# A change to a kernel

A Trainium2 kernel in raw Bass. Each change is traced through the code before it is run; then its result is given, and at the end why.

## The inputs

From the reference program:

~~~python
kernel_name = 'mk_metaformer_d4_conv_nchw96_r4_1760fa'
~~~

The reference program's inputs, by name, type and shape:

~~~text
x: float32 [16, 24, 56, 56]
L0_conv_w_qkv: float32 [24, 288]
L0_conv_pos_emb: float32 [169, 3]
L0_conv_w_out: float32 [96, 24]
L0_conv_b_out: float32 [24]
L0_ffn_W1: float32 [96, 24]
L0_ffn_b1: float32 [96]
L0_ffn_W2: float32 [24, 96]
L0_ffn_b2: float32 [24]
L1_conv_in_proj_w: float32 [96, 24]
L1_conv_conv2d_w: float32 [48, 1, 3, 3]
L1_conv_m_in_proj_w: float32 [96, 48]
L1_conv_m_conv1d_w: float32 [48, 1, 3]
L1_conv_m_conv1d_b: float32 [48]
L1_conv_m_x_proj_w: float32 [35, 48]
L1_conv_m_dt_proj_w: float32 [48, 3]
L1_conv_m_dt_proj_b: float32 [48]
L1_conv_m_A_log: float32 [48, 16]
L1_conv_m_D: float32 [48]
L1_conv_m_out_proj_w: float32 [48, 48]
L1_conv_out_proj_w: float32 [24, 48]
L1_ffn_W1: float32 [96, 24]
L1_ffn_b1: float32 [96]
L1_ffn_W2: float32 [24, 96]
L1_ffn_b2: float32 [24]
L2_conv_xw: float32 [64, 24]
L2_conv_xb: float32 [64]
L2_conv_bcw: float32 [128, 24]
L2_conv_bcb: float32 [128]
L2_conv_dw: float32 [64, 24]
L2_conv_db: float32 [64]
L2_conv_yw: float32 [64, 64]
L2_conv_yb: float32 [64]
L2_conv_mw: float32 [64, 256]
L2_conv_mb: float32 [64]
L2_conv_gw: float32 [64, 256]
L2_conv_gb: float32 [64]
L2_conv_ow: float32 [24, 64]
L2_conv_ob: float32 [24]
L2_ffn_W1: float32 [96, 24]
L2_ffn_b1: float32 [96]
L2_ffn_W2: float32 [24, 96]
L2_ffn_b2: float32 [24]
L3_conv_W_is: float32 [96, 24, 1, 3]
L3_conv_b_is: float32 [96]
L3_conv_W_ss: float32 [96, 24, 3]
L3_conv_b_ss: float32 [96]
L3_ffn_W1: float32 [96, 24]
L3_ffn_b1: float32 [96]
L3_ffn_W2: float32 [24, 96]
L3_ffn_b2: float32 [24]
~~~

## The kernel

This version passes the check below. Parts that the changes do not touch are left out, as marked.

~~~python
from contextlib import ExitStack
import numpy as np
import concourse.bass as bass
from concourse import mybir
F32 = mybir.dt.float32
BF16 = mybir.dt.bfloat16
F16 = mybir.dt.float16
E5M2 = mybir.dt.float8e5
U8 = mybir.dt.uint8
ALU = mybir.AluOpType
ACT = mybir.ActivationFunctionType
AX = mybir.AxisListType
P = 128
IMAGES = 16
C = 24
SIDE = 56
PIXELS = SIDE * SIDE
G = 4
J = IMAGES // G
ROWS = 7
N = ROWS * SIDE
K = PIXELS // N
CHUNKS = J * K
PAD = SIDE + 2
PADDED = PAD * PAD + 4
NP_ = ROWS * PAD
HID = 4 * C
BANK = 512
def reached(eng, sem, value):
    if isinstance(value, int) and value <= 0:
        return
    eng.wait_ge(sem, value)
class Buffers:
    def __init__(self, nc, ctx, tag):
        self.nc, self.ctx, self.tag = nc, ctx, tag
    def sbuf(self, name, shape, dt=F32):
        return self.ctx.enter_context(self.nc.sbuf_tensor(f"{self.tag}_{name}", shape, dt))
    def psum(self, name, shape, dt=F32):
        return self.ctx.enter_context(self.nc.psum_tensor(f"{self.tag}_{name}", shape, dt))
    def sem(self, name):
        return self.ctx.enter_context(self.nc.semaphore(f"{self.tag}_{name}"))
def load_exp_and_ln(nc):
    nc.scalar.add_instruction(mybir.InstLoadActFuncSet(
        name=nc.get_next_instruction_name(), act_func_set_id=EXP_AND_LN))
EXP_AND_LN = 6
def group_rows(tile, g):
    return tile[32 * g:32 * g + C]
class FeedForwardState:
    BLOCK = ["added", "centred", "squared", "varied", "logged", "scaled", "quantized", "hidden",
             "hidden16", "rectified", "hidden8", "summed", "summed16", "biased", "updated"]
    NORM = ["centred", "squared", "varied", "logged", "scaled", "normed"]
    def __init__(self, buf):
        self.mixed_in = [buf.sem(f"mixed_in{p}") for p in range(UNROLL)]
        self.stored = [buf.sem(f"stored{p}") for p in range(2)]
        self.ff = {n: buf.sem("ff_" + n) for n in self.BLOCK}
        self.ln = {n: buf.sem("ln_" + n) for n in self.NORM}
        self.weights_in = buf.sem("weights_in")
        self.prepared = buf.sem("prepared")
UNROLL = 4
AHEAD = 6
def feed_forward_phase(nc, x, mixed_dram, normed_dram, out_dram, w, st, layer):
    with ExitStack() as ctx:
        buf = Buffers(nc, ctx, f"f{layer + 1}")
        has_ff = layer >= 0
        last = layer == LAYERS - 1
        fb = max(layer, 0) * CHUNKS
        nb = (layer + 1) * CHUNKS
        centre = buf.sbuf("centre", [P, P])
        average = buf.sbuf("average", [P, P])
        w1f = buf.sbuf("w1f", [P, G, HID])
        w2f = buf.sbuf("w2f", [HID, G, P])
        w1 = buf.sbuf("w1", [P, G, HID], E5M2)
        w2 = buf.sbuf("w2", [HID, G, P], E5M2)
        b1f = buf.sbuf("b1f", [HID, 1])
        b2f = buf.sbuf("b2f", [P, 1])
        b1q = buf.sbuf("b1q", [HID, 1], E5M2)
        b2q = buf.sbuf("b2q", [P, 1], E5M2)
        b1 = buf.sbuf("b1", [HID, 1])
        b2 = buf.sbuf("b2", [P, 1])
        eps_t = buf.sbuf("eps_t", [P, 1])
        eps_c = buf.sbuf("eps_c", [P, 1])
        gate = buf.sbuf("gate", [P, 4])
        gate_bf = buf.sbuf("gate_bf", [P, P], BF16)
        zeros = buf.sbuf("zeros", [P, PAD + 4])
        mixed = [buf.sbuf(f"mixed{p}", [P, N]) for p in range(UNROLL)]
        squares = {s: buf.sbuf(f"squares_{s}", [P, N]) for s in ("ff", "ln")}
        logvar = {s: buf.sbuf(f"logvar_{s}", [P, N]) for s in ("ff", "ln")}
        rstd = {s: buf.sbuf(f"rstd_{s}", [P, N]) for s in ("ff", "ln")}
        xq = buf.sbuf("xq", [P, N], E5M2)
        h16 = buf.sbuf("h16", [HID, G, N], F16)
        hr = buf.sbuf("hr", [HID, G, N], F16)
        h8 = [buf.sbuf(f"h8{p}", [HID, G, N], E5M2) for p in range(2)]
        y16 = buf.sbuf("y16", [P, N], F16)
# ... lines 94 to 102 stand in the diff
        preps = 13 if has_ff else 7
        prep0 = 7 + layer * 13 if has_ff else 0
        def slots(eng, slot):
            def active(s):
                return [stage >= 0 and 0 <= s - stage < CHUNKS for stage in range(4)]
            for s in range(3):
                slot(s, 0, s, active(s))
            with eng.Fori(0, CHUNKS // UNROLL - 1) as t:
                for i in range(3, 3 + UNROLL):
# ... lines 112 to 117 stand in the diff
            @block.sync
            def _(sp):
                sp.dma_start(centre[:], w["centre"]).then_inc(st.weights_in, 16)
                sp.dma_start(average[:], w["average"]).then_inc(st.weights_in, 16)
                if has_ff:
                    sp.dma_start(w1f[:], w["ff_w1"][layer]).then_inc(st.weights_in, 16)
                    sp.dma_start(w2f[:], w["ff_w2"][layer]).then_inc(st.weights_in, 16)
                    sp.dma_start(b1f[:], w["ff_b1"][layer]).then_inc(st.weights_in, 16)
                    sp.dma_start(b2f[:], w["ff_b2"][layer]).then_inc(st.weights_in, 16)
                else:
                    sp.wait_ge(st.prepared, preps)
                    for g in range(G):
                        sp.dma_start(group_rows(x, g).rearrange("c (j n) -> c j n", j=J),
                                     w["x"].rearrange("(g j) c n -> g c j n", g=G)[g]).then_inc(
                                         st.weights_in, 16)
                    rows = normed_dram.rearrange("b c n -> (b c) n").rearrange(
                        "(i r) n -> i r n", i=3)
                    R = rows.shape[1]
                    for i in range(3):
                        sp.dma_start(rows[i, :, 0:PAD], zeros[0:R, 0:PAD]).then_inc(
                            st.weights_in, 16)
                        sp.dma_start(rows[i, :, (SIDE + 1) * PAD:PADDED], zeros[0:R, 0:PAD + 4]
                                     ).then_inc(st.weights_in, 16)
                sp.wait_ge(st.prepared, prep0 + preps)
                def load(c, b):
                    reached(sp, ff["added"], c - UNROLL + 1 + fb)
                    for g in range(G):
                        sp.dma_start(group_rows(mixed[b], g), mixed_dram[c + g * CHUNKS]
                                     ).then_inc(st.mixed_in[b], 16)
                def store(c, j, k, p):
                    if last:
                        sp.wait_ge(ff["updated"], c + 1 + fb)
                        for g in range(G):
                            sp.dma_start(dram_rows(out_dram, j, g, k * N, N),
                                         group_rows(x, g)[:, bass.ds(c * N, N)]
                                         ).then_inc(st.stored[p], 16)
                    else:
                        sp.wait_ge(ln["normed"], c + 1 + nb)
                        for g in range(G):
                            sp.dma_start(dram_rows(normed_dram, j, g, k * NP_ + PAD, NP_),
                                         group_rows(staged[p], g).rearrange("c r q -> c (r q)")
                                         ).then_inc(st.stored[p], 16)
                if has_ff:
                    for c in range(AHEAD):
                        load(c, c % UNROLL)
                if J > 1:
                    with sp.Fori(0, J - 1) as j:
                        with sp.Fori(0, K // UNROLL) as t:
                            for u in range(UNROLL):
                                c = j * K + t * UNROLL + u
                                store(c, j, t * UNROLL + u, u % 2)
                                if has_ff:
                                    load(c + AHEAD, (u + AHEAD) % UNROLL)
                for k in range(K):
                    c = (J - 1) * K + k
                    store(c, J - 1, k, k % 2)
                    if has_ff and c + AHEAD < CHUNKS:
                        load(c + AHEAD, (k + AHEAD) % UNROLL)
                for p in range(2):
                    sp.wait_ge(st.stored[p], G * 16 * (CHUNKS // 2) * (layer + 2))
                sp.wait_ge(st.weights_in, all_loads)
            @block.vector
            def _(dve):
                dve.memset(eps_t[:], 1e-5).then_inc(st.prepared, 1)
                dve.memset(eps_c[:], 1e-6).then_inc(st.prepared, 1)
                dve.memset(zeros[:], 0.0).then_inc(st.prepared, 1)
                dve.memset(staged[0][:], 0.0).then_inc(st.prepared, 1)
                dve.memset(staged[1][:], 0.0).then_inc(st.prepared, 1)
                dve.memset(gate_bf[:], 0.0).then_inc(st.prepared, 1)
                if has_ff:
                    for b in range(UNROLL):
                        dve.memset(mixed[b][:], 0.0)
                    dve.memset(gate[:], 0.0).then_inc(st.prepared, 2)
                    dve.wait_ge(st.weights_in, all_loads)
                    dve.tensor_copy(w1[:], w1f[:], saturate=False).then_inc(st.prepared, 1)
                    dve.tensor_copy(w2[:], w2f[:], saturate=False).then_inc(st.prepared, 1)
                    dve.tensor_copy(b1q[:], b1f[:], saturate=False).then_inc(st.prepared, 1)
                    dve.tensor_copy(b2q[:], b2f[:], saturate=False).then_inc(st.prepared, 1)
                    dve.wait_ge(st.prepared, prep0 + 12)
                    dve.tensor_copy(b1[:], b1q[:])
                    dve.tensor_copy(b2[:], b2q[:]).then_inc(st.prepared, 1)
                    dve.wait_ge(st.prepared, prep0 + 13)
                else:
                    dve.memset(x[:], 0.0).then_inc(st.prepared, 1)
                def quantize(c):
                    dve.wait_ge(ff["scaled"], c + 1 + fb)
                    reached(dve, ff["hidden"], (c + fb) * 2)
                    dve.memset(gate[:, 0:1], 0.0)
                    dve.tensor_tensor(xq[:], xc["ff"][:, 0:N], rstd["ff"][:], ALU.mult,
                                      saturate=False).then_inc(ff["quantized"], 1)
                def rectify(c, a):
                    dve.wait_ge(ff["hidden16"], (c + fb) * 2 + (a + 1))
                    reached(dve, ff["hidden8"], c + fb)
                    dve.tensor_scalar(hr[:, 2 * a:2 * a + 2, :], h16[:, 2 * a:2 * a + 2, :],
                                      b1[:, 0:1], 0.0, ALU.add, ALU.max
                                      ).then_inc(ff["rectified"], 1)
                def quantize_hidden(c, p):
                    dve.wait_ge(ff["rectified"], (c + fb + 1) * 2)
                    reached(dve, ff["summed"], c - 1 + fb)
                    dve.memset(gate[:, 1:2], 0.0)
                    dve.tensor_copy(h8[p][:], hr[:], saturate=False).then_inc(ff["hidden8"], 1)
                def add_mixed(c, turn, u):
                    dve.wait_ge(st.mixed_in[u], (turn + (layer * (CHUNKS // UNROLL) + 1)) * G * 16)
                    dve.tensor_tensor(x[:, bass.ds(c * N, N)], x[:, bass.ds(c * N, N)],
                                      mixed[u][:], ALU.add).then_inc(ff["added"], 1)
                def update(c):
                    dve.wait_ge(ff["biased"], c + 1 + fb)
                    dve.tensor_tensor(x[:, bass.ds(c * N, N)], x[:, bass.ds(c * N, N)],
                                       yb[:], ALU.add).then_inc(ff["updated"], 1)
                def add_bias(c):
                    dve.wait_ge(ff["summed16"], c + 1 + fb)
                    reached(dve, ff["updated"], c + fb)
                    dve.tensor_scalar(yb[:], y16[:], b2[:, 0:1], None,
                                      ALU.add).then_inc(ff["biased"], 1)
                def norm(c, turn, u):
                    dve.wait_ge(ln["scaled"], c + 1 + nb)
                    reached(dve, st.stored[u % 2], (turn * (UNROLL // 2) + (
                        u // 2 + (layer + 1) * (CHUNKS // 2))) * G * 16)
                    dve.tensor_tensor(staged[u % 2][:, :, 1:SIDE + 1],
                                      xc["ln"][:, 0:N].rearrange("c (r q) -> c r q", q=SIDE),
                                      rstd["ln"][:].rearrange("c (r q) -> c r q", q=SIDE),
                                      ALU.mult).then_inc(ln["normed"], 1)
# ... lines 240 to 258 stand in the diff
                load_exp_and_ln(nc)
                act.wait_ge(st.prepared, prep0 + preps)
                def square(s, name, base, c):
                    act.wait_ge(s["centred"], c + 1 + base)
                    act.activation(squares[name][:], xc[name][:, 0:N], ACT.Square
# ... lines 264 to 270 stand in the diff
                    act.activation(rstd[name][:], logvar[name][:], ACT.Exp, scale=-0.5
                                   ).then_inc(s["scaled"], 1)
                def round_hidden(c, a):
                    act.wait_ge(ff["hidden"], (c + fb) * 2 + (a + 1))
                    reached(act, ff["rectified"], (c + fb) * 2 + (a - 1))
                    act.activation(h16[:, 2 * a:2 * a + 2, :], hid[a][0:HID, :, 0:N], ACT.Copy
                                   ).then_inc(ff["hidden16"], 1)
                def round_result(c):
                    act.wait_ge(ff["summed"], c + 1 + fb)
                    reached(act, ff["biased"], c + fb)
# ... lines 281 to 298 stand in the diff
                pe.wait_ge(st.weights_in, all_loads)
                pe.wait_ge(st.prepared, prep0 + preps)
                def subtract_mean(s, name, base, ready, reader, c):
                    if ready is not None:
                        pe.wait_ge(ff[ready], c + 1 + fb)
                    reached(pe, s[reader], c + base)
# ... lines 305 to 312 stand in the diff
                    reached(pe, ff["hidden16"], (c + fb) * 2 + (a - 1))
                    pe.matmul(hid[a][:, 0, 0:2], gate_bf[:], gate_bf[:, 0:2],
                              start=True, stop=True)
                    for i in range(2):
                        mm = pe.matmul(hid[a][0:HID, i, 0:N], w1[:, 2 * a + i, :], xq[:],
                                       start=True, stop=True)
# ... lines 319 to 350 stand in the diff
def program(nc, w, out):
    with ExitStack() as ctx:
        buf = Buffers(nc, ctx, "all")
        x = buf.sbuf("x", [P, J * PIXELS])
        normed = nc.dram_tensor("normed", [IMAGES, C, PADDED], F32, kind="Internal").ap()
        mixed = nc.dram_tensor("mixed", [IMAGES * K, C, N], F32, kind="Internal").ap()
        st = FeedForwardState(buf)
        out_rows = out.rearrange("b c h w -> b c (h w)")
        feed_forward_phase(nc, x, mixed, normed, out_rows, w, st, -1)
        for layer in range(LAYERS):
            MIXERS[layer](nc, w, x, normed, mixed)
            feed_forward_phase(nc, x, mixed, normed, out_rows, w, st, layer)
HEADS = 3
HEAD_DIM = 32
WIN = 7
T = WIN * WIN
TP = 64
WINS = SIDE // WIN
PAIRS = WINS // 2
HT = HEADS * T
def attention_phase(nc, w, x, normed, mixed):
    with ExitStack() as ctx:
        buf = Buffers(nc, ctx, "att")
        chunks = IMAGES * K
        wq = buf.sbuf("wq", [HEAD_DIM, HEADS, C])
        wk = buf.sbuf("wk", [HEAD_DIM, HEADS, C])
        wv = buf.sbuf("wv", [HEAD_DIM, HEADS, C])
        wo = buf.sbuf("wo", [HEAD_DIM, HEADS, C])
        b_out = buf.sbuf("b_out", [C, 1])
        ident = buf.sbuf("ident", [P, P])
        gate = buf.sbuf("gate", [P, 4])
        mkeys = buf.sbuf("mkeys", [P, P])
        nvals = buf.sbuf("nvals", [P, 2, 2 * C])
        rows_in = [buf.sbuf(f"rows_in{p}", [C, ROWS, PAD]) for p in range(2)]
        xw = [buf.sbuf(f"xw{p}", [P, WINS, TP]) for p in range(2)]
        keys = [buf.sbuf(f"keys{p}", [P, WINS, HT]) for p in range(2)]
        vals = [buf.sbuf(f"vals{p}", [P, WINS, 2 * C]) for p in range(2)]
        top = [buf.sbuf(f"top{p}", [P, 2, 6]) for p in range(2)]
        prob = [buf.sbuf(f"prob{p}", [P, PAIRS * HEADS, TP]) for p in range(2)]
        total = [buf.sbuf(f"total{p}", [P, PAIRS * HEADS]) for p in range(2)]
        share = [buf.sbuf(f"share{p}", [P, PAIRS * HEADS]) for p in range(2)]
        pt = [buf.sbuf(f"pt{p}", [P, PAIRS, P]) for p in range(2)]
        pt2 = [buf.sbuf(f"pt2{p}", [P, PAIRS, P]) for p in range(2)]
        result = [buf.sbuf(f"result{p}", [C, ROWS, SIDE]) for p in range(2)]
        ps_keys = buf.psum("ps_keys", [P, BANK])
        ps_vals = buf.psum("ps_vals", [P, BANK])
        ps_scores = buf.psum("ps_scores", [P, 2, BANK])
        ps_t = buf.psum("ps_t", [P, PAIRS, P])
        ps_t2 = buf.psum("ps_t2", [P, PAIRS, P])
        ps_out = buf.psum("ps_out", [P, BANK])
        weights_in = buf.sem("weights_in")
        set_up = buf.sem("set_up")
        folded = buf.sem("folded")
        gated = buf.sem("gated")
        loaded = [buf.sem(f"loaded{p}") for p in range(2)]
        left = [buf.sem(f"left{p}") for p in range(2)]
        windowed, keyed, keys_sb, valued, vals_sb, scored, topped, shifted, exped, summed, \
            shared, normal, turned, pt_sb, pt2_sb, mixed_up, resulted = (
                buf.sem(n) for n in (
                    "windowed", "keyed", "keys_sb", "valued", "vals_sb", "scored", "topped",
                    "shifted", "exped", "summed", "shared", "normal", "turned", "pt_sb", "pt2_sb",
                    "mixed_up", "resulted"))
        def slots(eng, slot):
            slot(0, 0, 0, (True, False, False))
            slot(1, 1, 0, (True, True, False))
            with eng.Fori(0, chunks // 2 - 1) as t:
                for p in range(2):
                    slot(t * 2 + (2 + p), p, t + 1, (True, True, True))
            slot(chunks, 0, chunks // 2, (False, True, True))
            slot(chunks + 1, 1, chunks // 2, (False, False, True))
        with nc.Block() as block:
            @block.sync
            def _(sp):
                for tile, name in ((wq, "att_wq"), (wk, "att_wk"), (wv, "att_wv"), (wo, "att_wo"),
                                   (b_out, "att_b"), (ident, "ident")):
                    sp.dma_start(tile[:], w[name]).then_inc(weights_in, 16)
                sp.wait_ge(set_up, 4)
                for p in range(2):
                    sp.dma_start(xw[p][32:32 + T], w["att_onehot"]).then_inc(weights_in, 16)
                    sp.dma_start(keys[p][32:32 + T], w["att_bias"]).then_inc(weights_in, 16)
                with sp.Fori(0, IMAGES) as b:
                    with sp.Fori(0, K // 2) as t:
                        for p in range(2):
                            sp.wait_ge(windowed, b * K + t * 2)
                            sp.dma_start(
                                rows_in[p][:].rearrange("c r q -> c (r q)"),
                                normed[b, :, bass.ds((t * 2 + p) * NP_ + PAD, NP_)]
# ... lines 438 to 442 left out
            def _(pool):
                pool.wait_ge(weights_in, 10 * 16)
                pool.wait_ge(set_up, 9)
                def windows(c, p, turn):
                    pool.wait_ge(loaded[p], turn * 16 + 16)
                    reached(pool, scored, c - 1)
                    reached(pool, gated, c)
                    pool.tensor_tensor(gate[:, 2:3], gate[:, 0:1], gate[:, 1:2], ALU.add
                                       ).then_inc(gated, 1)
                    src = rows_in[p][:, :, 1:SIDE + 1].rearrange("c r (w s) -> c w r s", w=WINS)
                    dst = xw[p][0:C, :, 0:T].rearrange("c w (r s) -> c w r s", r=WIN)
                    for half in range(2):
                        o = pool.tensor_copy(dst[:, 4 * half:4 * half + 4],
                                             src[:, 4 * half:4 * half + 4])
                    o.then_inc(windowed, 1)
                def normalize(c, p):
                    pool.wait_ge(shared, c + 1)
                    pool.tensor_tensor(prob[p][:, :, 0:T], prob[p][:, :, 0:T],
                                       share[p][:].unsqueeze(2).to_broadcast(
                                           [P, PAIRS * HEADS, T]), ALU.mult).then_inc(normal, 1)
                windows(0, 0, 0)
                windows(1, 1, 0)
                with pool.Fori(0, chunks // 2 - 1) as t:
                    normalize(t * 2, 0)
                    windows(t * 2 + 2, 0, t + 1)
                    normalize(t * 2 + 1, 1)
                    windows(t * 2 + 3, 1, t + 1)
                normalize(chunks - 2, 0)
                normalize(chunks - 1, 1)
            @block.tensor
            def _(pe):
                pe.wait_ge(weights_in, 10 * 16)
                for h in range(HEADS):
                    pe.matmul(ps_keys[0:C, 32 * h:32 * h + C], wk[:, h, :], wq[:, h, :],
                              start=True, stop=True)
                    mm = pe.matmul(ps_vals[0:C, C * h:C * h + C], wv[:, h, :], wo[:, h, :],
                                   start=True, stop=True)
                mm.then_inc(folded, 1)
                def keys_product(c, p):
                    pe.wait_ge(windowed, c + 1)
                    reached(pe, keys_sb, c)
                    pe.matmul(ps_keys[0:96, 0:N], mkeys[:, 0:96], xw[p][:, :, 0:T], start=True,
                              stop=True).then_inc(keyed, 1)
                def values_product(c, p):
                    reached(pe, vals_sb, c)
                    for win in range(WINS):
                        for half in range(2):
                            mm = pe.matmul(ps_vals[64 * half:64 * half + TP,
                                                   win * 2 * C:(win + 1) * 2 * C],
                                           xw[p][:, win, :], nvals[:, half, :],
                                           start=True, stop=True)
                    mm.then_inc(valued, 1)
                def scores(c, p):
                    pe.wait_ge(keys_sb, c + 1)
                    reached(pe, shifted, c)
                    for win in range(WINS):
                        q, half = win // 2, win % 2
                        mm = pe.matmul(ps_scores[64 * half:64 * half + TP, q // 2,
                                                 (q % 2) * HT:(q % 2 + 1) * HT],
                                       xw[p][:, win, :], keys[p][:, win, :], start=True, stop=True)
                    mm.then_inc(scored, 1)
                def turn_probabilities(c, p):
                    pe.wait_ge(normal, c + 1)
                    reached(pe, pt_sb, c)
                    reached(pe, pt2_sb, c)
                    for q in range(PAIRS):
                        pe.transpose(ps_t[:, q, :], prob[p][:, 3 * q:3 * q + 2, :].rearrange(
                            "i h j -> i (h j)"), ident[:])
                        mm = pe.transpose(ps_t2[0:TP, q, :], prob[p][:, 3 * q + 2, :], ident[:])
                    mm.then_inc(turned, 1)
                def weigh_values(c, p):
                    pe.wait_ge(pt_sb, c + 1)
                    pe.wait_ge(pt2_sb, c + 1)
                    reached(pe, resulted, c)
                    for win in range(WINS):
                        q, half = win // 2, win % 2
                        cols = slice(win * T, (win + 1) * T)
                        pe.matmul(ps_out[0:C, cols], vals[p][:, win, 0:C],
                                  pt[p][:, q, 64 * half:64 * half + T], start=True, stop=False)
                        mm = pe.matmul(ps_out[0:C, cols], vals[p][:, win, C:2 * C],
                                       pt2[p][:, q, 64 * half:64 * half + T], start=False,
                                       stop=True)
                    mm.then_inc(mixed_up, 1)
# ... lines 526 to 535 stand in the diff
                pe.wait_ge(set_up, 9)
                slots(pe, slot)
            @block.scalar
            def _(act):
                act.wait_ge(set_up, 9)
                def take_keys(c, p):
                    act.wait_ge(keyed, c + 1)
                    reached(act, scored, c - 1)
                    for h in range(HEADS):
                        o = act.activation(keys[p][0:C, :, h * T:(h + 1) * T],
                                           ps_keys[32 * h:32 * h + C, 0:N].rearrange(
                                               "c (w t) -> c w t", w=WINS), ACT.Copy)
                    o.then_inc(keys_sb, 1)
                def take_values(c, p):
                    act.wait_ge(valued, c + 1)
                    reached(act, mixed_up, c - 1)
                    act.activation(vals[p][:].rearrange("t w c -> t (w c)"),
                                   ps_vals[:, 0:WINS * 2 * C], ACT.Copy).then_inc(vals_sb, 1)
                def exponentials(c, p):
                    act.wait_ge(shifted, c + 1)
                    act.activation(prob[p][:, :, 0:T], prob[p][:, :, 0:T], ACT.Exp
                                   ).then_inc(exped, 1)
                def take_turned(c, p):
                    act.wait_ge(turned, c + 1)
                    reached(act, mixed_up, c - 1)
                    act.activation(pt[p][:], ps_t[:], ACT.Copy).then_inc(pt_sb, 1)
                def store(c, p):
                    act.wait_ge(resulted, c + 1)
                    act.dma_start(mixed[c], result[p][:].rearrange("c r q -> c (r q)")
                                  ).then_inc(left[p], 16)
                def slot(s, p, turn, on):
                    if on[0]:
                        take_keys(s, p)
                        take_values(s, p)
                    if on[1]:
                        take_turned(s - 1, 1 - p)
                    if on[2]:
                        store(s - 2, p)
                    if on[0]:
                        exponentials(s, p)
                slots(act, slot)
            @block.vector
            def _(dve):
                for p in range(2):
                    dve.memset(xw[p][:], 0.0).then_inc(set_up, 1)
                    dve.memset(keys[p][:], 0.0).then_inc(set_up, 1)
                for p in range(2):
                    dve.memset(pt2[p][:], 0.0)
                    dve.memset(prob[p][:], 0.0).then_inc(set_up, 1)
                dve.memset(nvals[:], 0.0).then_inc(set_up, 1)
                dve.memset(gate[:], 0.0)
                dve.memset(mkeys[:], 0.0).then_inc(set_up, 1)
                dve.wait_ge(folded, 1)
                dve.wait_ge(set_up, 8)
                dve.tensor_scalar(
                    mkeys[0:C, 0:96].rearrange("c (h k) -> c h k", h=HEADS)[:, :, 0:C],
                    ps_keys[0:C, 0:96].rearrange("c (h k) -> c h k", h=HEADS)[:, :, 0:C],
                    float(HEAD_DIM) ** -0.5, None, ALU.mult)
                dve.tensor_copy(nvals[0:C, 0, 0:C], ps_vals[0:C, 0:C])
                dve.tensor_copy(nvals[0:C, 0, C:2 * C], ps_vals[0:C, 2 * C:3 * C])
                dve.tensor_copy(nvals[0:C, 1, 0:C], ps_vals[0:C, C:2 * C]).then_inc(set_up, 1)
                def subtract_maximum(c, p):
                    dve.wait_ge(scored, c + 1)
                    s = ps_scores[:, :, 0:2 * HT].rearrange("i b (g j) -> i b g j", j=T)
                    dve.tensor_reduce(top[p][:], s, AX.X, ALU.max).then_inc(topped, 1)
                    dve.wait_ge(topped, c + 1)
                    reached(dve, turned, c - 1)
                    dve.tensor_tensor(
                        prob[p][:, :, 0:T].rearrange("i (b g) j -> i b g j", b=2), s,
                        top[p][:].unsqueeze(3).to_broadcast([P, 2, 6, T]), ALU.subtract
                    ).then_inc(shifted, 1)
                def take_turned(c, p):
                    dve.wait_ge(turned, c + 1)
                    reached(dve, mixed_up, c - 1)
                    dve.tensor_copy(pt2[p][0:TP], ps_t2[0:TP]).then_inc(pt2_sb, 1)
                def sums(c, p):
                    dve.wait_ge(exped, c + 1)
                    dve.tensor_reduce(total[p][:], prob[p][:, :, 0:T], AX.X, ALU.add
                                      ).then_inc(summed, 1)
                    dve.wait_ge(summed, c + 1)
# ... lines 616 to 624 left out
                def slot(s, p, turn, on):
                    if on[1]:
                        sums(s - 1, 1 - p)
                    if on[2]:
                        finish(s - 2, p, turn - 1)
# ... lines 630 to 646 left out
def mamba_phase(nc, w, x, normed, mixed):
    with ExitStack() as ctx:
        buf = Buffers(nc, ctx, "mam")
# ... lines 650 to 716 left out
        ps_g = buf.psum("ps_g", [P, BANK])
        ps_z = buf.psum("ps_z", [P, BANK])
        ps_d = buf.psum("ps_d", [P, BANK])
        ps_dt = [buf.psum(f"ps_dt{i}", [P, BANK]) for i in range(2)]
        ps_u = [buf.psum(f"ps_u{i}", [P, BANK]) for i in range(2)]
        ps_y = buf.psum("ps_y", [P, BANK])
# ... lines 723 to 747 left out
        with nc.Block() as block:
            @block.sync
            def _(sp):
# ... lines 751 to 758 left out
                with sp.Fori(0, IMAGES) as b:
                    with sp.Fori(0, K // 2) as t:
                        for p in range(2):
                            sp.wait_ge(projected, b * K + t * 2)
                            for tap in range(TAPS_A + TAPS_B):
# ... lines 764 to 766 left out
                                sp.dma_start(
                                    tile[C * row:C * row + C].rearrange("c r q -> c (r q)"),
                                    normed[b, :, bass.ds(start, NP_)]).then_inc(taps_in[p], 16)
# ... lines 770 to 773 left out
            def _(pe):
# ... lines 775 to 801 left out
                def repeat_bc(c, p):
                    pe.wait_ge(bcs, c + 1)
                    pe.wait_ge(activated, min(c + 3, chunks) if isinstance(c, int) else c + 3)
                    pe.wait_ge(activated2, min(c + 2, chunks) if isinstance(c, int) else c + 2)
# ... lines 806 to 820 left out
                def gather(c, g):
# ... lines 822 to 825 left out
                    pe.matmul(ps_y[0:D, 0:N], sel_y[:, g, :], hc[g % 2][:], start=(g == 0),
                              stop=(g == GROUPS - 1)).then_inc(gathered, 1)
                def out_inner(c):
                    pe.wait_ge(zed, c + 1)
                    reached(pe, resulted, c)
                    pe.matmul(ps_y[Z0:M2, 0:N], w_mo[:], y_z[:], start=True,
                              stop=True).then_inc(mixed_out, 1)
                def out_outer(c):
                    pe.wait_ge(gated, c + 1)
                    pe.matmul(ps_y[Z0:Z0 + C, 0:N], w_out[:], y_gate[:], start=True,
# ... lines 836 to 870 left out
            def _(act):
# ... lines 872 to 896 left out
                def log(c):
                    load_exp_and_ln(nc)
                    reached(act, dts, c)
                    act.activation(log1[:], ex[:], ACT.Ln, bias=one[0:D, 0:1]
# ... lines 901 to 925 left out
                def store(c, p, n_left):
                    act.wait_ge(finished, c + 1)
                    reached(act, left[p], n_left * 16)
                    act.activation(result[p][:], ps_y[Z0:Z0 + C, 0:N], ACT.Copy
# ... lines 930 to 962 left out
            def _(dve):
# ... lines 964 to 1076 left out
                def skip(c, r):
                    dve.wait_ge(gathered, (c + 1) * GROUPS)
                    dve.scalar_tensor_tensor(y_skip[Z0:M2, :], xz[r][0:D, :], skip_w[:, 0:1],
                                             ps_y[0:D, 0:N], ALU.mult, ALU.add
                                             ).then_inc(skipped, 1)
                def gate_out(c, r):
                    dve.wait_ge(mixed_out, c + 1)
                    dve.tensor_tensor(y_gate[Z0:M2, :], ps_y[Z0:M2, 0:N],
# ... lines 1085 to 1120 left out
            def _(pool):
# ... lines 1122 to 1140 left out
                def times_z(c, r):
                    after = (c + 1) * GROUPS + 2
                    pool.wait_ge(weighed, min(after, chunks * GROUPS) if isinstance(c, int)
# ... lines 1144 to 1165 left out
def four_scan_phase(nc, w, x, normed, mixed):
    with ExitStack() as ctx:
        buf = Buffers(nc, ctx, "scan")
# ... lines 1169 to 1195 left out
        ps_in = [buf.psum(f"ps_in{i}", [P, BANK]) for i in range(4)]
        ps_merged = buf.psum("ps_merged", [P, BANK])
        ps_gate = buf.psum("ps_gate", [P, BANK])
        ps_out = buf.psum("ps_out", [P, BANK])
# ... lines 1200 to 1211 left out
        def stages(eng, slot, tail):
            def stage(f, b, half):
                peeled = b is not None and isinstance(b, int) and b == 0
# ... lines 1215 to 1236 left out
        with nc.Block() as block:
            @block.sync
            def _(sp):
# ... lines 1240 to 1245 left out
                with sp.Fori(0, pairs) as i:
                    with sp.Fori(0, K // 2) as t:
                        for p in range(2):
                            sp.wait_ge(projected, done(i * K + (t * 2 + p) - 2, 4))
                            for image in range(2):
                                sp.dma_start(
                                    xin[p][32 * image:32 * image + C].rearrange(
                                        "c r q -> c (r q)"),
                                    normed[i + image * pairs, :, bass.ds((t * 2 + p) * NP_ + PAD, NP_)]
# ... lines 1255 to 1299 left out
            def _(act):
# ... lines 1301 to 1319 left out
                def slot(f, b, half, t, p, has_tail):
# ... lines 1321 to 1335 left out
                    if f is not None:
                        c = f * K + (t * 2 + p)
                        at = bass.ds((t * 2 + p) * N, N)
                        if not isinstance(f, int) or f > 1:
# ... lines 1340 to 1439 left out
def row_lstm_phase(nc, w, x, normed, mixed):
    with ExitStack() as ctx:
        buf = Buffers(nc, ctx, "lstm")
# ... lines 1443 to 1450 left out
        added = [buf.sbuf(f"added{p}", [P, J, SIDE]) for p in range(2)]
        squashed = [buf.sbuf(f"squashed{p}", [P, J, SIDE]) for p in range(2)]
        ps = [buf.psum(f"ps{p}", [P, GATES, BANK]) for p in range(2)]
# ... lines 1454 to 1464 left out
        with nc.Block() as block:
            @block.sync
            def _(sp):
# ... lines 1468 to 1470 left out
                for g in range(G):
                    for j in range(J):
                        sp.dma_start(group_rows(xs, g)[:, j].rearrange("c y q -> c (y q)"),
                                     normed[j * G + g, :, 0:PAD * PAD]).then_inc(weights_in, 16)
# ... lines 1475 to 1486 left out
            def _(pe):
                pe.wait_ge(zeroed, 2)
                pe.wait_ge(weights_in, 16 * (2 + IMAGES + G))
                def from_input(y, p):
                    if not isinstance(y, int):
# ... lines 1492 to 1499 left out
                def row(y, p, last):
# ... lines 1501 to 1509 left out
                    if not last:
# ... lines 1511 to 1514 left out
            def _(act):
                def row(y, p, last):
# ... lines 1517 to 1531 left out
            def _(dve):
# ... lines 1533 to 1536 left out
                def row(y, p, last):
# ... lines 1538 to 1543 left out
                    dve.tensor_tensor(added[p][:], gates[p][:, 1], new[p][:], ALU.mult
# ... lines 1545 to 1547 left out
                    dve.tensor_tensor(cell[:], kept[p][:], added[p][:], ALU.add
# ... lines 1549 to 1557 left out
def laid_out(a):
# ... lines 1559 to 1563 left out
    w["average"] = inside / f(C)
# ... lines 1565 to 1575 left out
    w.update(ff_w1=ff_w1, ff_w2=ff_w2, ff_b1=ff_b1, ff_b2=ff_b2)
# ... lines 1577 to 1704 left out
~~~

## The check

Each version is built for the chip and then run in the instruction-level simulator with its race detector on. The run must end, and the outputs must be finite and agree with the reference within bounds. A version can fail by a data race, a semaphore race, a deadlock, NaN or inf, wrong values, a read of memory that it has not written, or a refusal by the build. The simulator fills memory that was never written with NaN and refuses most reads of bytes that still belong to an earlier tile.

## Change 1, to the kernel above

~~~diff
--- before.py
+++ after.py
@@ -94,9 +94,10 @@
         yb = buf.sbuf("yb", [P, N], F16)
         staged = [buf.sbuf(f"staged{p}", [P, ROWS, PAD]) for p in range(2)]
         xc = {s: buf.psum(f"xc_{s}", [P, BANK]) for s in ("ff", "ln")}
-        var = buf.psum("var", [P, BANK])
+        var_ff = buf.psum("var_ff", [P, BANK])
         hid = [buf.psum(f"hid{a}", [P, 2, BANK]) for a in range(2)]
         ps_y = buf.psum("ps_y", [P, BANK])
+        var = {"ff": var_ff, "ln": ps_y}
         ff, ln = st.ff, st.ln
         loads_first, loads_ff = (2 + G + 6) * 16, 6 * 16
         all_loads = loads_first + (layer + 1) * loads_ff
@@ -112,6 +113,8 @@
                     slot(t * UNROLL + i, t + i // UNROLL, i % UNROLL, [True] * 4)
             for s in range(CHUNKS - 1, CHUNKS + 3):
                 slot(s, s // UNROLL, s % UNROLL, active(s))
+        def has_next(s):
+            return not isinstance(s, int) or s + 1 < CHUNKS
         def dram_rows(dram, j, g, start, length):
             return dram[j + g * J, :, bass.ds(start, length)]
         with nc.Block() as block:
@@ -240,19 +243,17 @@
                 def slot(s, turn, u, on):
                     if has_ff and on[0]:
                         quantize(s)
-                        if not (isinstance(s, int) and s + 1 == CHUNKS):
-                            add_mixed(s + 1, turn + int(u == UNROLL - 1), (u + 1) % UNROLL)
+                    if has_ff and has_next(s):
+                        add_mixed(s + 1, turn + int(u == UNROLL - 1), (u + 1) % UNROLL)
+                    if has_ff and on[2]:
+                        add_bias(s - 2)
+                        update(s - 2)
                     if has_ff and on[1]:
                         rectify(s - 1, 0)
                         rectify(s - 1, 1)
                         quantize_hidden(s - 1, (u - 1) % 2)
                     if not last and on[3]:
                         norm(s - 3, turn - int(u < 3), (u - 3) % UNROLL)
-                    if has_ff and on[2]:
-                        add_bias(s - 2)
-                        update(s - 2)
-                if has_ff:
-                    add_mixed(0, 0, 0)
                 slots(dve, slot)
             @block.scalar
             def _(act):
@@ -264,7 +265,7 @@
                                    ).then_inc(s["squared"], 1)
                 def inverse_deviation(s, name, base, eps, reader, c):
                     act.wait_ge(s["varied"], c + 1 + base)
-                    act.activation(logvar[name][:], var[:, 0:N], ACT.Ln,
+                    act.activation(logvar[name][:], var[name][:, 0:N], ACT.Ln,
                                    bias=eps[:, 0:1]).then_inc(s["logged"], 1)
                     act.wait_ge(s["logged"], c + 1 + base)
                     reached(act, s[reader], c + base)
@@ -281,18 +282,21 @@
                     act.activation(y16[:], ps_y[:, 0:N], ACT.Copy).then_inc(ff["summed16"], 1)
                 def slot(s, turn, u, on):
                     if has_ff and on[0]:
-                        square(ff, "ff", fb, s)
+                        inverse_deviation(ff, "ff", fb, eps_t, "quantized", s)
+                    if has_ff and on[2]:
+                        round_result(s - 2)
                     if not last and on[3]:
                         square(ln, "ln", nb, s - 3)
-                    if has_ff and on[0]:
-                        inverse_deviation(ff, "ff", fb, eps_t, "quantized", s)
                     if has_ff and on[1]:
                         round_hidden(s - 1, 0)
+                    if has_ff and has_next(s):
+                        square(ff, "ff", fb, s + 1)
+                    if has_ff and on[1]:
                         round_hidden(s - 1, 1)
                     if not last and on[3]:
                         inverse_deviation(ln, "ln", nb, eps_c, "normed", s - 3)
-                    if has_ff and on[2]:
-                        round_result(s - 2)
+                if has_ff:
+                    square(ff, "ff", fb, 0)
                 slots(act, slot)
             @block.tensor
             def _(pe):
@@ -305,8 +309,9 @@
                     pe.matmul(xc[name][:, 0:N], centre[:], x[:, bass.ds(c * N, N)],
                               start=True, stop=True).then_inc(s["centred"], 1)
                 def variance(s, name, base, c):
+                    reached(pe, s["logged"], c + base)
                     pe.wait_ge(s["squared"], c + 1 + base)
-                    pe.matmul(var[:, 0:N], average[:], squares[name][:],
+                    pe.matmul(var[name][:, 0:N], average[:], squares[name][:],
                               start=True, stop=True).then_inc(s["varied"], 1)
                 def hidden_units(c, a):
                     pe.wait_ge(ff["quantized"], c + 1 + fb)
@@ -319,32 +324,35 @@
                     mm.then_inc(ff["hidden"], 1)
                 def second_product(c, p):
                     pe.wait_ge(ff["hidden8"], c + fb + 1)
+                    if not last:
+                        reached(pe, ln["logged"], c - 1 + nb)
                     reached(pe, ff["summed16"], c + fb)
                     pe.matmul(ps_y[:, 0:2], gate_bf[:], gate_bf[:, 0:2], start=True, stop=True)
                     for g in range(G):
                         mm = pe.matmul(ps_y[:, 0:N], w2[:, g, :], h8[p][:, g, :],
                                        start=(g == 0), stop=(g == G - 1))
                     mm.then_inc(ff["summed"], 1)
+                def front(c):
+                    subtract_mean(ff, "ff", fb, "added", "quantized", c)
+                    variance(ff, "ff", fb, c)
                 def slot(s, turn, u, on):
-                    if has_ff and on[0]:
-                        subtract_mean(ff, "ff", fb, "added", "quantized", s)
-                        reached(pe, ff["logged"], s + fb)
-                        if not last:
-                            reached(pe, ln["logged"], s - 3 + nb)
-                        variance(ff, "ff", fb, s)
-                    if not last and on[3]:
-                        subtract_mean(ln, "ln", nb, "updated" if has_ff else None, "normed", s - 3)
+                    if has_ff and on[2]:
+                        second_product(s - 2, u % 2)
                     if has_ff and on[1]:
                         hidden_units(s - 1, 0)
                         hidden_units(s - 1, 1)
                     if not last and on[3]:
-                        if has_ff and on[0]:
-                            reached(pe, ff["logged"], s + 1 + fb)
-                        else:
-                            reached(pe, ln["logged"], s - 3 + nb)
+                        subtract_mean(ln, "ln", nb, "updated" if has_ff else None, "normed", s - 3)
+                    if has_ff and has_next(s):
+                        subtract_mean(ff, "ff", fb, "added", "quantized", s + 1)
+                    if not last and on[3]:
+                        if has_ff:
+                            pe.wait_ge(ff["summed16"], (s - 1 if on[2] else CHUNKS) + fb)
                         variance(ln, "ln", nb, s - 3)
-                    if has_ff and on[2]:
-                        second_product(s - 2, u % 2)
+                    if has_ff and has_next(s):
+                        variance(ff, "ff", fb, s + 1)
+                if has_ff:
+                    front(0)
                 slots(pe, slot)
 LAYERS = 4
 MIXERS = []
@@ -526,10 +534,10 @@
                 def slot(s, p, turn, on):
                     if on[0]:
                         keys_product(s, p)
+                        values_product(s, p)
                     if on[2]:
                         weigh_values(s - 2, p)
                     if on[0]:
-                        values_product(s, p)
                         scores(s, p)
                     if on[1]:
                         turn_probabilities(s - 1, 1 - p)
~~~

### Trace

1. Hunks in order.
 - PSUM: `var` becomes `var_ff`. The dict `var` maps "ff" to `var_ff` and "ln" to `ps_y`.
 - Helper `has_next(s)`: true for a register value, or when s + 1 < CHUNKS.
 - Vector slot: `add_mixed(s + 1, ...)` moves under `has_next`, `add_bias`/`update` move ahead of `rectify`, and the two lines `if has_ff:` / `add_mixed(0, 0, 0)` before `slots(dve, slot)` are removed.
 - Scalar: `inverse_deviation` reads `var[name]`, the slot is reordered, `square(ff, "ff", fb, s + 1)` runs one chunk ahead, and `square(ff, "ff", fb, 0)` is put before `slots`.
 - Tensor: `variance` gets a wait on `logged` and writes `var[name]`; `second_product` waits on `ln["logged"]`; the slot is reordered; `front(0)` is put before `slots`.
 - Attention tensor slot: `values_product` moves ahead of `weigh_values`.

2. PSUM space. `xc` takes two banks, `var_ff` one, `hid` two tensors of two banks each, and `ps_y` one. The sum is 8 banks, the same as before, and the Trainium skill gives 8 per partition. Each matmul output is at most N = 7 * 56 = 392 fp32, inside one bank. Space closes.

3. Phase layer = -1, which runs first. `has_ff` is False, so `front(0)`, `square(ff, ..., 0)` and every ff branch are skipped. CHUNKS = 4 * 8 = 32.
 At s = 3, PE runs `subtract_mean(ln, 0)` with `ready` None, then `variance(ln, 0)`, whose `logged` wait is for 0, and writes `ps_y`.
 ACT squares, then reads `ps_y` in Ln and increments `logged`. At s = 4, `variance(ln, 1)` waits `logged` >= 1 before writing the bank again. At the last slot, s = 34, it waits for 31. Could `second_product` collide on `ps_y` here? It is under `has_ff`, so it is absent. This phase runs through.

4. Attention. Could moving `values_product` form a cycle?
 `values_product(s)` waits `vals_sb` >= s, from `take_values(s - 1)`, which itself waits `mixed_up` >= s - 2. That count comes from `weigh_values(s - 3)`, in PE slot s - 1, before `values_product(s)`.
 For s = 2: `vals_sb` >= 2 comes from `take_values(1)`, which waits `mixed_up` >= 0. No cycle there.
 `take_values(2)` waits `mixed_up` >= 1, from `weigh_values(0)`, which in PE slot 2 follows `values_product(2)` and needs `pt_sb` >= 1, from ACT slot 1. The overwrite of `vals[p]` keeps its guard `reached(act, mixed_up, c - 1)`. `xw[p]` is still read before `scores` of the same slot, and `windows` waits on `scored`. Part of the Vector slot is left out; the printed lines close this.

5. Phase layer = 0: who issues the first `add_mixed`? Here fb = 0, and `ff["added"]` is still 0, since layer -1 issued no add. The only increment printed for it is in `add_mixed`:
 `mixed[u][:], ALU.add).then_inc(ff["added"], 1)`.
 The only call left is `add_mixed(s + 1, turn + int(u == UNROLL - 1), (u + 1) % UNROLL)`. `slots` begins with `for s in range(3): slot(s, 0, s, active(s))`, so the first s is 0 and the first call is for chunk 1. No slot has s = -1. The hunk drops seven lines and adds five (19 to 17), and it prints the whole tail of the Vector block down to `slots(dve, slot)`, so the call for chunk 0 stands nowhere else.

6. Is chunk 0 still needed? On PE, after the set-up waits, `front(0)` runs `subtract_mean(ff, "ff", fb, "added", "quantized", 0)`, whose first line is `pe.wait_ge(ff[ready], c + 1 + fb)`: `added` >= 1. So PE waits for one Vector add.
 Could chunk 1's add satisfy that count? That would be wrong data but no hang at this wait, so the Vector order decides.

7. Vector at s = 0. `on[0]` is True, so `quantize(0)` is issued first: `dve.wait_ge(ff["scaled"], c + 1 + fb)`, that is `scaled` >= 1. `add_mixed(1, 0, 1)` comes after it on the same queue, and the Trainium skill states that the Vector queue is strict FIFO. So the add cannot pass the blocked wait.

8. Who raises `scaled`? ACT's Exp in `inverse_deviation(ff, ..., 0)`, which waits `varied` >= 1. Before it, ACT issues `square(ff, "ff", fb, 0)`, which waits `centred` >= 1. `centred` comes from the matmul in `subtract_mean(0)`, after the PE's `added` wait. `varied` comes from `variance(0)` in the same `front(0)`, later still.
 The cycle is closed: PE waits `added` for Vector, Vector waits `scaled` for ACT, ACT waits `centred` for PE. All three semaphores stay at 0 in layer 0.

9. Can the sync engine break it? Its loads increment only `mixed_in`. `load(4, 0)` waits `added` >= 4 - 4 + 1 = 1, so it stops as well. `prepared` and `weights_in` are not involved, and no other engine increments `added`.

10. Remaining new accesses, were the first add present. `variance(ln, s - 3)` writes `ps_y` after `summed16` >= s - 1, the count of `round_result(s - 2)`. The next `second_product(s - 1)` waits `ln["logged"]` >= s - 2 + nb, the count after chunk s - 3's Ln. At s = 34, `on[2]` is False and the wait is CHUNKS. These order the shared bank.
 `update(s - 2)` ahead of `rectify(s - 1)` waits `biased`, fed by `round_result(s - 2)`, which ACT issues right after `inverse_deviation(s)`. That needs `second_product(s - 2)`, first in PE slot s and fed by `hidden8` from Vector slot s - 1. No second cycle appears.

11. Weighing. The bank sharing and the attention move close. The missing first `add_mixed(0, 0, 0)` leaves PE, ACT, Vector and sync blocked at the start of layer 0 on every schedule, before any ff result is produced. Wrong values from an unadded chunk 0 would come only after that point. The forecast is a hang.

Verdict before the run: it deadlocks (chance of passing: 3 in 100).

### Result

The version deadlocked.

~~~text
DeadlockException: Deadlock detected!
simulate(): machine quiescent with 21 timeline(s) still parked — deadlock:
  core 0 I-1095: parked on SemWait { wait: SyncWait { sync_type: semaphore, id: 106, ant_name: Some("all_ff_added"), wait_mode: sem_ge_imm, wait_value: Some(1), wait_reg: None }, receive_overhead_ns: 0 }
  core 0 I-1450: parked on SemWait { wait: SyncWait { sync_type: semaphore, id: 111, ant_name: Some("all_ff_scaled"), wait_mode: sem_ge_imm, wait_value: Some(1), wait_reg: None }, receive_overhead_ns: 7 }
  core 0 I-1757: parked on SemWait { wait: SyncWait { sync_type: semaphore, id: 107, ant_name: Some("all_ff_centred"), wait_mode: sem_ge_imm, wait_value: Some(1), wait_reg: None }, receive_overhead_ns: 8 }
[cut]
~~~

## Trying a fix

Steps 5 to 8 found this fault. I-1095 is the PE wait for all_ff_added at 1, I-1450 the Vector wait for all_ff_scaled at 1, and I-1757 the ACT wait for all_ff_centred at 1. The repair must supply chunk 0's add before Vector's first slot.

~~~diff
--- before.py
+++ after.py
@@ -255,4 +255,6 @@
                     if not last and on[3]:
                         norm(s - 3, turn - int(u < 3), (u - 3) % UNROLL)
+                if has_ff:
+                    add_mixed(0, 0, 0)
                 slots(dve, slot)
             @block.scalar
~~~

The restored add needs only mixed_in[0], which load(0, 0) raises without waiting for an add, so added reaches 1 and PE, ACT and Vector can start. Counts then match: one add before the slots and 31 under has_next make CHUNKS = 32. The remaining risk is a fault hidden until now in the reordered slots or in the sharing of ps_y, including the slack of the loads, whose order step 10 finds closed. Chance of passing: 85 in 100.

The patched version passed the check.

The pass confirms that chunk 0's missing add caused the hang, and the patch cures it, restoring two removed lines and giving up nothing else of the change; the version was not run on a chip. "I-1095 is the PE wait" is likely false: numbers rise in block order, so it is likely sync's `load(4, 0)`, with PE's wait above 1757. Nor does "whose order step 10 finds closed" hold for the loads: that step treats `ps_y` and `update`.

## Why change 1 failed

When the loop's own call serves only chunk s + 1 and a wait needs chunk 0's count, something ahead of the loop must supply that count; here it is a prologue call. Before the change, `add_mixed(0, 0, 0)` stood ahead of `slots(dve, slot)`, so the add waited for no result of slot 0. The rule comes from the code's semaphore counts together with in-order queues; the Trainium skill's page "Debugging Trainium Hangs" names an unsatisfiable set of semaphore waits as a cause of hangs. On a chip, the same ring would hang (not run).

The trace in hindsight. The forecast of a hang was right, and steps 5 to 8 decided it. Step 9's sync wait, 4 - 4 + 1 = 1, recounts correctly; the loads could not open the ring because they increment only `mixed_in`.

Step 4 leaned on an attention Vector slot that is partly left out. The patched version keeps the attention move and the shared `ps_y` and passes, which bears out steps 4 and 10 in the simulator, though no run tested either hunk alone. On the chip they were not run.

To carry over. When a software pipeline is reordered so that each slot prepares chunk s + 1, check, for each stage that runs one chunk ahead, that chunk 0 is still served before the first slot that needs it, and follow the first wait of each engine to the instruction that raises it.
